# A change to a kernel

A Trainium2 kernel in raw Bass. Each change is traced through the code before it is run; then its result is given, and at the end why.

## The inputs

From the reference program:

~~~python
kernel_name = 'mk_gnn_preln_d4_gnn_r16_18b6f2'
~~~

The reference program's inputs, by name, type and shape:

~~~text
x: float32 [3125, 128]
src: int32 [100000]
dst: int32 [100000]
edge_attr_16: float32 [100000, 16]
edge_type_8: int32 [100000]
edge_weight: float32 [100000]
L0_gnn_W: float32 [128, 128]
L0_gnn_att_src: float32 [8, 16]
L0_gnn_att_dst: float32 [8, 16]
L0_gnn_bias: float32 [128]
L0_gnn_gamma: float32 [128]
L0_gnn_beta: float32 [128]
L1_gnn_comp1: float32 [8, 8]
L1_gnn_V1: float32 [8, 128, 128]
L1_gnn_bias1: float32 [128]
L1_gnn_comp2: float32 [8, 8]
L1_gnn_V2: float32 [8, 128, 128]
L1_gnn_bias2: float32 [128]
L2_gnn_Wq: float32 [128, 512]
L2_gnn_bq: float32 [512]
L2_gnn_Wk: float32 [128, 512]
L2_gnn_bk: float32 [512]
L2_gnn_Wv: float32 [128, 512]
L2_gnn_bv: float32 [512]
L2_gnn_Wskip: float32 [128, 128]
L2_gnn_bskip: float32 [128]
L2_gnn_Wbeta: float32 [384]
L2_gnn_gn_weight: float32 [128]
L2_gnn_gn_bias: float32 [128]
L2_gnn_gn_mean_scale: float32 [128]
L3_gnn_ee_w1: float32 [16, 128]
L3_gnn_ee_b1: float32 [128]
L3_gnn_ee_g1: float32 [128]
L3_gnn_ee_bb1: float32 [128]
L3_gnn_ee_w2: float32 [128, 128]
L3_gnn_ee_b2: float32 [128]
L3_gnn_mlp_w1: float32 [128, 128]
L3_gnn_mlp_b1: float32 [128]
L3_gnn_mlp_g1: float32 [128]
L3_gnn_mlp_bb1: float32 [128]
L3_gnn_mlp_w2: float32 [128, 128]
L3_gnn_mlp_b2: float32 [128]
L3_gnn_mlp_g2: float32 [128]
L3_gnn_mlp_bb2: float32 [128]
~~~

## The kernel

This version passes the check below. Parts that the changes do not touch are left out, as marked.

~~~python
from contextlib import ExitStack
import concourse.bass as bass
from concourse import mybir
F32 = mybir.dt.float32
I32 = mybir.dt.int32
ALU = mybir.AluOpType
ACT = mybir.ActivationFunctionType
AX_X = mybir.AxisListType.X
P = 128
N = 3125
E = 100000
D = 128
NT = -(-N // P)
NLAST = N - (NT - 1) * P
NP = NT * P
SUPER = 2 * P
ST = -(-E // SUPER)
SS = 416
K = 2 * SS
SETS = K // 8
NQ = 4
JB = 104
# ... lines 23 to 32 left out
PR = PC * PB
# ... lines 34 to 36 left out
NW = NT * D
ARENA = 30720
def build(nc, t, out):
    ctx = ExitStack()
    with ctx:
        def sb(name, shape, dt=F32):
            return ctx.enter_context(nc.sbuf_tensor(name, shape, dt))
        stage_sems = []
        def sem(name):
            stage_sems.append(nc.alloc_semaphore(name=name))
            return stage_sems[-1]
# ... lines 48 to 51 left out
        def dram(name, shape, dt=F32):
            return nc.dram_tensor(name, shape, dt, kind="Internal").ap()
        X = sb("X", [P, NW])
        H = sb("H", [P, NW])
        HT = sb("HT", [P, NP])
        idx_a = sb("idx_a", [P, PR], I32)
        idx_b = sb("idx_b", [P, PR], I32)
        idx_src, idx_row = idx_a[:, 0:K], idx_b[:, 0:2 * ST]
        idx_pair, npair = idx_a[:, 0:PR], idx_b[0:1, 0:PR]
        idx_last = idx_a[:, 0:2 * ST]
        drel = sb("drel", [P, K])
        wgt = sb("wgt", [P, K])
        pair_e = sb("pair_e", [P, PC], I32)
# ... lines 65 to 70 stand in the diff
        lastmask = sb("lastmask", [P, P])
        iota_row = sb("iota_row", [P, P])
        pidx = sb("pidx", [P, 1])
        small = sb("small", [P, 192])
        A = sb("arena", [P, ARENA])
# ... lines 76 to 81 stand in the diff
        tab_rel = dram("tab_rel", [NP * R_REL, D])
        tab_x = dram("tab_x", [NP, D])
        tab_h = dram("tab_h", [NP, D])
        tab_u = dram("tab_u", [TN4, P, P])
        c_rows = dram("c_rows", [4, NP])
        a_rows = dram("a_rows", [TN4, P])
        pair_key = dram("pair_key", [1, NB])
        pair_n = dram("pair_n", [PC, PB], I32)
        pair_nf = dram("pair_nf", [PC, PB])
        pair_d = dram("pair_d", [PR, P])
        pair_s = dram("pair_s", [PR, P])
# ... lines 93 to 98 stand in the diff
            return ap.unsqueeze(len(ap.shape)).to_broadcast(list(ap.shape) + [n])
        def bc_mid(ap, n):
            return ap.unsqueeze(1).to_broadcast([ap.shape[0], n, ap.shape[1]])
# ... lines 102 to 120 left out
        def node_view(dram_ap, full):
            if full:
                return dram_ap[0:(NT - 1) * P, :].rearrange("(t p) f -> p t f", p=P)
            return dram_ap[(NT - 1) * P:N, :]
        GROUPS = [(4 * g, min(4 * g + 4, NT)) for g in range(7)]
        def stage_norm(name, table=False, then=None):
# ... lines 127 to 131 left out
            with nc.Block() as block:
                if table:
                    @block.sync
                    def _(sp):
                        sp.dma_start(es, edge_sum).then_inc(s_e, 16)
                        sp.dma_start(idx_last, t["src_t"]).then_inc(s_ix, 16)
                        rows = tab_h.rearrange("(t p) f -> p t f", p=P)
                        for g, (a, b) in enumerate(GROUPS):
                            sp.wait_ge(s_h, g + 1)
                            sp.dma_start(rows[:, a:b, :], v3(H[:, a * D:b * D])).then_inc(s_o, 16)
# ... lines 142 to 177 left out
                def _(act):
                    if then:
                        then.scalar_first(act)
                    for g, (a, b) in enumerate(GROUPS):
                        act.wait_ge(s_cen, g + 1)
                        nc.scalar.activation(sq[:, a * D:b * D], H[:, a * D:b * D], ACT.Square).then_inc(s_sq, 1)
                    act.wait_ge(s_var, 1)
                    nc.scalar.activation(std, var, ACT.Sqrt).then_inc(s_std, 1)
                    if not table:
                        for g, (a, b) in enumerate(GROUPS):
                            act.wait_ge(s_t, g + 1)
                            nc.scalar.copy(HT[:, a * P:b * P], PS[:, a * P:b * P]).then_inc(s_te, 1)
# ... lines 190 to 220 left out
        def stage_begin():
            s_x, s_row, s_zero = sem("s_x"), sem("s_row"), sem("s_zero")
            s_iota, s_const, s_key, s_keyb = sem("s_iota"), sem("s_const"), sem("s_key"), sem("s_keyb")
            s_step, s_gath, s_slot, s_tp, s_nw, s_rows, s_nt = (
                sem(x) for x in ("s_step", "s_gath", "s_slot", "s_tp", "s_nw", "s_rows", "s_nt"))
# ... lines 226 to 237 left out
            sl = [A[:, 8192 + 1024 * i:8192 + 1024 * (i + 1)] for i in range(4)]
            s_cen, s_sq, s_var, s_std, s_h, s_t, s_te = (sem("n0" + x) for x in
                                                         ("_cen", "_sq", "_var", "_std", "_h", "_t", "_te"))
            s_w, s_mm, s_ev, s_st, s_tab, s_ad = (sem("g0_" + x) for x in ("w", "mm", "ev", "st", "tab", "ad"))
            o = 12288
            mu, lvar, std = A[:, o:o + NT], A[:, o + 32:o + 32 + NT], A[:, o + 64:o + 64 + NT]
            sq = A[:, o + 128:o + 128 + NW]
# ... lines 245 to 251 stand in the diff
            ad = A[:, 30464:30464 + NT * 8]
            with nc.Block() as block:
                @block.sync
                def _(sp):
                    sp.dma_start(last_i, t["dst"][:, SUPER - 1:SUPER].rearrange("s o -> o s"),
                                 allow_slow_non_contiguous=True).then_inc(s_row, 16)
                    sp.wait_ge(s_zero, 1)
                    sp.dma_start(v3(X[:, 0:(NT - 1) * D]), node_view(t["x"], True)).then_inc(s_x, 16)
                    sp.dma_start(X[0:NLAST, (NT - 1) * D:NW], node_view(t["x"], False)).then_inc(s_x, 16)
                    sp.dma_start(w, t["L0_gnn_W"]).then_inc(s_w, 16)
                    bcast_load(sp, asb, t["L0_gnn_att_src"].rearrange("h c -> (h c)")).then_inc(s_w, 16)
                    bcast_load(sp, adb, t["L0_gnn_att_dst"].rearrange("h c -> (h c)")).then_inc(s_w, 16)
# ... lines 264 to 266 left out
                    sp.dma_start(e_rows.rearrange("b p -> p b"), e_i[0:JB, :],
                                 allow_slow_non_contiguous=True).then_inc(s_nw, 16)
                    sp.wait_ge(s_nw, 32)
                    sp.dma_start(estep[:], e_rows.rearrange("b p -> (b p)").unsqueeze(0)).then_inc(s_nt, 16)
                    sp.dma_start(ntile[:], n_rows.rearrange("b p -> (b p)").unsqueeze(0)).then_inc(s_nt, 16)
                    sp.wait_ge(s_slot, 1)
                    sp.dma_start(drel_rows.rearrange("(b p) e -> p b e", p=JB),
# ... lines 274 to 282 stand in the diff
                def _(pool):
                    nc.gpsimd.iota(iota_i, [[1, P]], base=0, channel_multiplier=0)
                    nc.gpsimd.iota(pidx_i, [[1, 1]], base=0, channel_multiplier=1)
                    nc.gpsimd.iota(s_i, [[1, ST]], base=0, channel_multiplier=0)
                    nc.gpsimd.iota(j_i, [[JB, 4]], base=0, channel_multiplier=1).then_inc(s_iota, 1)
                    pool.wait_ge(s_const, 1)
                    nc.gpsimd.affine_select(out=ident[:], in_=ones[:], compare_op=ALU.is_equal, fill=0.0, base=0,
                                            pattern=[[-1, P]], channel_multiplier=1)
                    nc.gpsimd.affine_select(out=lastmask[:], in_=ones[:], compare_op=ALU.is_ge, fill=0.0,
                                            base=NLAST - 1, pattern=[[0, P]], channel_multiplier=-1).then_inc(s_const, 1)
                    pool.wait_ge(s_step, 1)
                    for n, name in enumerate(("dst", "src", "weight")):
                        for b in range(4):
                            o = raw[n][0:JB, b * SUPER:(b + 1) * SUPER]
                            pool.indirect_dma_start(
                                out=o if name == "weight" else o.bitcast(I32), out_offset=None, in_=t[name],
                                in_offset=bass.IndirectOffsetOnAxis(ap=e_i[0:JB, b:b + 1], axis=0)).then_inc(s_gath, 16)
                    pool.wait_ge(s_w, 48)
                    pool.wait_ge(s_ev, 7)
                    nc.gpsimd.tensor_tensor(v3(dsts), tab[:, :, 0:D], bc_mid(adb, NT), ALU.mult).then_inc(s_ad, 1)
                @block.scalar
                def _(act):
                    for g, (a, b) in enumerate(GROUPS):
                        act.wait_ge(s_cen, g + 1)
                        nc.scalar.activation(sq[:, a * D:b * D], H[:, a * D:b * D], ACT.Square).then_inc(s_sq, 1)
                    act.wait_ge(s_var, 1)
                    nc.scalar.activation(std, lvar, ACT.Sqrt).then_inc(s_std, 1)
                    for g, (a, b) in enumerate(GROUPS):
                        act.wait_ge(s_t, g + 1)
                        nc.scalar.copy(HT[:, a * P:b * P], PS[:, a * P:b * P]).then_inc(s_te, 1)
# ... lines 313 to 318 stand in the diff
                    dve.memset(X[:, (NT - 1) * D:NW], 0.0).then_inc(s_zero, 1)
                    dve.memset(ones[:], 1.0).then_inc(s_const, 1)
                    dve.wait_ge(s_iota, 1)
                    dve.tensor_copy(iota_row[:], iota_i)
# ... lines 323 to 328 stand in the diff
                    ch(dve.tensor_scalar(key, key, float(NT - 1), None, ALU.min))
                    dve.tensor_tensor(key, key, sidx_f, ALU.add).then_inc(s_key, 1)
# ... lines 331 to 367 left out
                    dve.wait_ge(s_ev, 7)
# ... lines 369 to 381 left out
                def _(pe):
                    pe.wait_ge(s_key, 1)
                    pe.wait_ge(s_const, 2)
                    nc.tensor.matmul(PS[:, 0:ST], ones[0:1, :], key, start=True, stop=True).then_inc(s_keyb, 1)
# ... lines 386 to 389 left out
                    for i, src in enumerate((sl[0], sl[1], raw[2])):
                        for g in range(2):
                            pe.wait_ge(s_ev, min(2 * i + g + 1, 7))
# ... lines 393 to 399 left out
        EDGE_W = [A[:, 29000 + D * i:29000 + D * (i + 1)] for i in range(3)]
        def stage_edges(table, edge_w):
            RG, GROUPS_N, W, WY = 16, -(-ST // 4), 2 * D + 1, D + 1
            ACC = A[:, 0:NT * W]
            o = 6432
            G = A[:, o:o + RG * 1024]
# ... lines 406 to 412 left out
            full = [sem(f"s2_g{q}") for q in range(RG)]
            landed = sem("s2_landed")
            attr_full = [sem(f"s2_at{q}") for q in range(NQ)]
            m_done, w_done, sum_done, add_done, z_done, r_done, s_ones, s_pos, s_ew = (
                sem("s2_" + x) for x in ("m", "w", "s", "a", "z", "r", "one", "pos", "ew"))
            with nc.Block() as block:
# ... lines 419 to 436 left out
                def _(pool):
                    for g in range(GROUPS_N):
                        if g >= RG:
                            pool.wait_ge(sum_done, 4 * (g - RG + 7))
                        for c in range(8 * g, min(8 * g + 8, 2 * ST)):
# ... lines 442 to 445 left out
                            ).then_inc(full[g % RG], 16)
                            if g and c == 8 * g + 2:
                                pool.wait_ge(full[(g - 1) % RG], 128 * ((g - 1) // RG + 1))
                                pool.sem_inc(landed, 1)
                    last = GROUPS_N - 1
                    pool.wait_ge(full[last % RG], 128 * (last // RG) + 16 * (2 * ST - 8 * last))
# ... lines 452 to 469 left out
                def _(pe):
# ... lines 471 to 481 left out
                    pe.wait_ge(s_pos, 3)
# ... lines 483 to 504 left out
                def _(dve):
# ... lines 506 to 511 left out
                    dve.tensor_scalar(pos, estep[:], 4 * RG - 1, None, ALU.bitwise_and).then_inc(s_pos, 1)
# ... lines 513 to 522 left out
                    for s in range(SETS):
# ... lines 524 to 526 left out
                        for u, n in enumerate(tiles):
                            ss = 4 * s + u
                            dve.wait_ge(sum_done, ss + 1)
                            for v, (lo, hi) in enumerate(((0, W // 2), (W // 2, W))):
                                if ss or v:
                                    dve.wait_ge(add_done, 2 * ss + v)
                                a = ACC[:, bass.ds(n * W + lo, hi - lo)]
                                dve.tensor_tensor(a, a, PS[:, u * 512 + lo:u * 512 + hi], ALU.add).then_inc(add_done, 1)
            return ACC
        def stage_gat(ad, aside):
            LAG, RG = 8, 12
            CH = SETS // 4
            RS, W = 5, 136
            B7 = PS[:, 3584:4096]
            EXP = [PS[:, 2560 + 512 * i:2816 + 512 * i] for i in range(2)]
            G = A[:, 256:256 + RG * 1088]
            o = 256 + RG * 1088
            DB = [A[:, o + 1024 * i:o + 1024 * (i + 1)] for i in range(2)]
            MT = [A[:, o + 2048 + 1024 * i:o + 3072 + 1024 * i] for i in range(2)]
            M = [A[:, o + 4096 + 1024 * i:o + 5120 + 1024 * i] for i in range(2)]
            ACC = A[:, o + 6144:o + 6144 + NT * W]
            o += 6144 + NT * W
            assert o <= 24576
            Y = [att[:, 1088 * i:1088 * (i + 1)].rearrange("p (k h c) -> p k h c", k=8, h=8) for i in range(2)]
# ... lines 551 to 557 left out
            e1 = [att[:, 4640 + 64 * i:4704 + 64 * i] for i in range(2)]
            o = 4768
            T33, L33, R33 = (att[0:2, o + 136 * i:o + 136 * i + 132] for i in range(3))
            o += 408
            F32_, LB, RB, PV, QV = (att[0:2, o + 128 * i:o + 128 * (i + 1)] for i in range(5))
            o += 640
            OH, BD = att[0:2, o:o + 128], att[0:2, o + 128:o + 136]
# ... lines 565 to 571 stand in the diff
            s_db = [sem(f"f_db{q}") for q in range(2)]
            s_kd = [sem(f"f_kd{q}") for q in range(2)]
            (mt_done, s_ab, mm_done, read_done, e_done, t1_done, x_done, mask_done, f_done, t2_done, r_done, d_ready,
             fx_done, pq_ready, t3_done, p_done, d_done, t4_done, ex_done, scale_done, m_done, y_done, sum_done,
             add_done, copy_done, s_row, w_done) = (sem("f_" + x) for x in (
                 "mt", "ab", "mm", "rd", "e", "t1", "x", "mask", "f", "t2", "r", "dr", "fx", "pr", "t3", "p", "d", "t4",
# ... lines 578 to 583 stand in the diff
                return (s // 4 - 1, s % 4) if 4 <= s < SETS + 4 else (None, None)
            with nc.Block() as block:
                @block.sync
                def _(sp):
                    def load_dst(s):
                        sp.dma_start(DB[s % 2], rows[0:1, s * 1024:(s + 1) * 1024].to_broadcast([P, 1024])
                                     ).then_inc(s_db[s % 2], 16)
                    def load_key(c):
# ... lines 592 to 597 stand in the diff
                                 allow_slow_non_contiguous=True).then_inc(s_row, 16)
                    sp.dma_start(kl, slots[:, P - 1:P].rearrange("c o -> o c").to_broadcast([2, K]),
                                 allow_slow_non_contiguous=True).then_inc(s_row, 16)
                    sp.dma_start(r0, drel_rows.rearrange("(c j) e -> c (j e)", j=16)[:, 0:1].rearrange("c o -> o c")
# ... lines 602 to 621 stand in the diff
                                in_offset=bass.IndirectOffsetOnAxis(ap=idx_src[:, 8 * s + k:8 * s + k + 1], axis=0)
                            ).then_inc(full[s % RG], 16)
                @block.scalar
                def _(act):
                    def onehots(s):
# ... lines 627 to 632 left out
                        nc.scalar.activation(MT[s % 2], MT[s % 2], ACT.Relu, bias=ones[:, 0:1], scale=-1.0
                                             ).then_inc(mt_done, 1)
                    def copy_weights(s):
                        act.wait_ge(ex_done, s // 4 + 1)
                        if s >= 2:
# ... lines 638 to 649 stand in the diff
                            if c:
                                act.wait_ge(d_done, c)
                            nc.scalar.copy(XS, B7[:, 128:384]).then_inc(x_done, 1)
                        elif b == 2:
                            act.wait_ge(d_ready, c + 1)
                            nc.scalar.activation(fx, dd, ACT.Exp, scale=flag(c)).then_inc(fx_done, 1)
                        elif b == 3:
                            act.wait_ge(t4_done, c + 1)
                            if c >= 2:
                                act.wait_ge(y_done, 4 * (c - 1))
                            nc.scalar.activation(EXP[c % 2], B7[:, 128:384], ACT.Exp).then_inc(w_done, 1)
# ... lines 661 to 666 stand in the diff
                    relation = aside.vector(dve)
                    dve.memset(ACC, 0.0).then_inc(add_done, 1)
                    def flags():
# ... lines 670 to 701 left out
                    def chain(c):
                        sl = slice(32 * c, 32 * c + 32)
# ... lines 704 to 741 left out
                    def add_up(s):
# ... lines 743 to 745 left out
                        for u, n in enumerate(tiles):
# ... lines 747 to 750 left out
                            dve.tensor_tensor(a, a, PS[:, b:b + W], ALU.add).then_inc(add_done, 1)
                    def weigh(s):
                        if s >= 2:
                            dve.wait_ge(sum_done, 4 * (s - 1))
                        for k in range(8):
                            ins = dve.tensor_scalar(M[s % 2][:, k * P:(k + 1) * P], iota_row[:],
                                                    drel[:, 8 * s + k:8 * s + k + 1], None, ALU.is_equal)
# ... lines 758 to 776 stand in the diff
                        dve.tensor_tensor(e3, B7[:, 0:64].rearrange("p (k h) -> p k h", h=8), g[:, :, D:D + 8], ALU.add
                                          ).then_inc(read_done, 1)
# ... lines 779 to 782 left out
                    for s in range(SETS + LAG + 1):
# ... lines 784 to 788 left out
                        if LAG <= s < SETS + LAG:
                            weigh(s - LAG)
                        if s > LAG:
# ... lines 792 to 797 stand in the diff
                def _(pe):
                    def score_products(s):
# ... lines 800 to 810 left out
                    def softmax_step(s):
# ... lines 812 to 822 left out
                        elif b == 1:
# ... lines 824 to 826 left out
                            nc.tensor.transpose(B7[0:2, 256:384], s3[:, :, P - 1], ident[:]).then_inc(t2_done, 1)
# ... lines 828 to 838 left out
                    def sums(s, half):
                        for u in range(2 * half, 2 * half + 2):
                            ss = 4 * s + u
                            if ss >= RS:
                                pe.wait_ge(add_done, ss - RS + 2)
                            b = (ss % RS) * 512
                            for g in range(2):
                                k = 2 * u + g
                                ins = nc.tensor.matmul(PS[:, b:b + W], M[s % 2][:, k * P:(k + 1) * P],
# ... lines 848 to 853 stand in the diff
                        if s >= SETS and step_of(s)[1] is not None:
                            softmax_step(s)
                        if s >= LAG:
                            pe.wait_ge(copy_done, s - LAG + 1)
                            pe.wait_ge(y_done, s - LAG + 1)
                            sums(s - LAG, 0)
                        if s < SETS and step_of(s)[1] is not None:
# ... lines 861 to 866 stand in the diff
            G = A[:, 0:RG * 1024]
            M = [att[:, 1024 * i:1024 * (i + 1)] for i in range(RM)]
            pos = HT[0:1, 2368:2368 + SS].bitcast(I32)
            first = A[:, 30208:30720]
            full = [sem(f"{name}_g{q}") for q in range(RG)]
            s_first, s_pos, m_done, sum_done = (sem(name + x) for x in ("_first", "_pos", "_m", "_s"))
            with nc.Block() as block:
                @block.sync
                def _(sp):
                    sp.dma_start(v3(first), bias.unsqueeze(0).unsqueeze(0).to_broadcast([P, 4, D])).then_inc(s_first, 16)
# ... lines 877 to 883 left out
                def _(pool):
                    for g in range(GROUPS_N):
                        if g >= RG:
                            pool.wait_ge(sum_done, g - RG + 7)
                        for c in range(8 * g, min(8 * g + 8, 2 * ST)):
# ... lines 889 to 892 left out
                            ).then_inc(full[g % RG], 16)
                @block.vector
                def _(dve):
                    parts = aside.vector(dve)
                    parts.update(plan.vector(dve))
                    dve.tensor_scalar(pos, estep[:], 4 * RG - 1, None, ALU.bitwise_and).then_inc(s_pos, 1)
# ... lines 899 to 910 left out
                def _(pe):
# ... lines 912 to 915 left out
                    pe.wait_ge(s_pos, 1)
                    for s in range(SETS):
# ... lines 918 to 922 left out
                        if s < GROUPS_N:
                            pe.wait_ge(full[s % RG], 128 * (s // RG) + 16 * min(8, 2 * ST - 8 * s))
# ... lines 925 to 932 left out
        def stage_last_sum(name, table):
            RG, RM, NS, GROUPS_N, QUADS = 16, 4, 8, -(-ST // 4), ST // 16
            G = A[:, 0:RG * 1024]
            o = RG * 1024
            SEL = [A[:, o + 512 * i:o + 512 * (i + 1)] for i in range(NS)]
# ... lines 938 to 961 stand in the diff
                q, v = s // 4 + 1, s % 4
                return [(q, c) for c in range(*((0, 8), (8, 16), (16, NT), (0, 0))[v])] if q < QUADS else []
            with nc.Block() as block:
                @block.sync
                def _(sp):
                    for q in range(QUADS):
                        if q >= 2:
                            sp.wait_ge(sel_act, NA * (q - 1))
                            sp.wait_ge(sel_dve, ND * (q - 1))
                        sp.dma_start(SRC[q % 2].rearrange("p (u e) -> p u e", u=4),
                                     last_src[q, :, 3, P:2 * P].unsqueeze(0).to_broadcast([P, 4, P])
                                     ).then_inc(s_src[q % 2], 16)
                @block.gpsimd
                def _(pool):
                    for g in range(GROUPS_N):
                        if g >= RG:
                            pool.wait_ge(sum_done, g - RG + 7)
                        for c in range(8 * g, 8 * g + gathers(g)):
# ... lines 980 to 983 left out
                            ).then_inc(full[g % RG], 16)
                @block.scalar
                def _(act):
                    def distance(j):
                        q, c = j // NA, ACT_TILES[j % NA]
                        if j % NA == 0:
                            act.wait_ge(s_src[q % 2], 16 * (q // 2 + 1))
                        if j >= 2:
                            act.wait_ge(sel_act, j - 1)
                        nc.scalar.activation(DIST[j % 2], SRC[q % 2], ACT.Abs, bias=away[:, c:c + 1]
                                             ).then_inc(dist_done, 1)
                    def select(j):
                        i = NT * (j // NA) + ACT_TILES[j % NA]
                        act.wait_ge(dist_done, j + 1)
                        if i >= NS:
                            act.wait_ge(pick_done, i - NS + 1)
                        nc.scalar.activation(SEL[i % NS], DIST[j % 2], ACT.Relu, bias=ones[:, 0:1], scale=-1.0
                                             ).then_inc(sel_act, 1)
                    def rows_out(q):
                        act.wait_ge(pick_done, NT * (q + 1))
                        nc.scalar.copy(ROWS_T, BANK).then_inc(rows_done, 1)
                    def rows_in(q):
                        act.wait_ge(turn_done, q + 1)
                        if 4 * q >= RG:
                            act.wait_ge(sum_done, 4 * q + 3 - RG + 7)
# ... lines 1009 to 1015 stand in the diff
                            distance(j + 1)
                        if j < NA * QUADS:
                            select(j)
                        if j >= NA + 1 and (j - 1) % NA == 0:
                            rows_out((j - 1) // NA - 1)
                        if j >= NA + 4 and (j - 4) % NA == 0:
# ... lines 1022 to 1031 stand in the diff
                        i = NT * q + c
                        if c == DVE_TILES[0]:
                            dve.wait_ge(s_src[q % 2], 16 * (q // 2 + 1))
                        if i >= NS:
                            dve.wait_ge(pick_done, i - NS + 1)
                        dve.tensor_scalar(SEL[i % NS], SRC[q % 2], node[:, c:c + 1], None, ALU.is_equal
                                          ).then_inc(sel_dve, 1)
# ... lines 1039 to 1052 left out
                def _(pe):
                    def pick(q, c):
                        i = NT * q + c
                        if c in DVE_TILES:
                            pe.wait_ge(sel_dve, ND * q + DVE_TILES.index(c) + 1)
                        else:
                            pe.wait_ge(sel_act, NA * q + ACT_TILES.index(c) + 1)
                        if c == 0 and q:
                            pe.wait_ge(made, q)
                        nc.tensor.matmul(BANK, H[:, c * D:(c + 1) * D], SEL[i % NS], start=(c == 0),
                                         stop=(c == NT - 1)).then_inc(pick_done, 1)
                    def turn(q):
                        pe.wait_ge(rows_done, q + 1)
                        for u in range(4):
                            ins = nc.tensor.transpose(BANK[:, u * P:(u + 1) * P], ROWS_T[:, u * P:(u + 1) * P], ident[:])
                        ins.then_inc(turn_done, 1)
# ... lines 1069 to 1074 left out
                    pe.wait_ge(s_pos, 1)
                    for s in range(SETS):
# ... lines 1077 to 1083 left out
                        if s % 4 == 0 and s // 4 < QUADS:
                            pe.wait_ge(made, s // 4 + 1)
                        if s < GROUPS_N:
                            pe.wait_ge(full[s % RG], 16 * sum(gathers(g) for g in range(s % RG, s + 1, RG)))
# ... lines 1088 to 1095 left out
        def bn_vector(dve, ch, Z, gamma, beta, v, mean_scale=None, by_group=None):
# ... lines 1097 to 1118 left out
        def bn_sems(name):
            return tuple(sem(f"{name}_bn{x}") for x in ("z", "cen", "sq", "sum", "var", "std"))
# ... lines 1121 to 1131 left out
        def stage_gat_end(ACC):
# ... lines 1133 to 1138 left out
            bias, gam, bet, mean, var, std = (A[:, o + D * i:o + D * (i + 1)] for i in range(6))
            with nc.Block() as block:
                @block.sync
                def _(sp):
                    bcast_load(sp, bias, t["L0_gnn_bias"]).then_inc(s_w, 16)
# ... lines 1144 to 1146 left out
                def _(dve):
# ... lines 1148 to 1155 left out
                    for a, b in GROUPS:
                        z = v3(Z[:, a * D:b * D])
                        dve.tensor_tensor(z, z, bc_mid(bias, b - a), ALU.add).then_inc(bn[0], 1)
# ... lines 1159 to 1178 left out
        class RelTable:
            def __init__(self, name, i, base, beside=None, ahead=None):
                self.i, self.beside, self.ahead = i, beside, ahead
                self.s_w, self.s_mm, self.s_ea, self.s_ev = (sem(name + x) for x in ("_w", "_mm", "_ea", "_ev"))
# ... lines 1183 to 1185 left out
            def sync(self, sp, s_h):
# ... lines 1187 to 1190 left out
                for a in range(NT):
                    sp.wait_ge(self.s_ea, a + 1)
                    sp.wait_ge(self.s_ev, a + 1)
# ... lines 1194 to 1207 left out
            def vector(self, dve):
                for a in range(NT):
# ... lines 1210 to 1215 left out
                    dve.tensor_copy(self.tb[a % 4][:, 0:512], PS[:, b:b + 512]).then_inc(self.s_ev, 1)
            def scalar(self, act):
                for a in range(NT):
# ... lines 1219 to 1222 left out
                    nc.scalar.copy(self.tb[a % 4][:, 512:1024], PS[:, b:b + 512]).then_inc(self.s_ea, 1)
# ... lines 1224 to 1261 left out
        def stage_edge_sum(name, ACC, base):
# ... lines 1263 to 1266 left out
            w2, b2, bias = EDGE_W
# ... lines 1268 to 1312 left out
        class Queries:
# ... lines 1314 to 1384 left out
            def scalar_first(self, act):
                o, scale = 3584, -(float(D) ** -0.5)
# ... lines 1387 to 1418 left out
            def scalar(self, act):
                for g in range(7):
# ... lines 1421 to 1428 left out
                    nc.scalar.activation(self.crow[:, 512 * g:512 * g + n], PS[0:4, 3584:3584 + n], ACT.Identity,
                                         bias=self.beta).then_inc(self.s_ce, 1)
# ... lines 1431 to 1439 left out
        def stage_attention():
            NG, RG, RU, W = PR // 4, 12, 6, 129
            ACC = A[:, 0:TN4 * W]
            o = TN4 * W
            G = A[:, o:o + RG * 4 * W]
# ... lines 1445 to 1466 left out
            full = [sem(f"a_g{q}") for q in range(RG)]
# ... lines 1468 to 1473 left out
            rows = pair_d.rearrange("j e -> (j e)").unsqueeze(0)
            with nc.Block() as block:
# ... lines 1476 to 1505 left out
                def _(pe):
# ... lines 1507 to 1512 left out
                    def turn(g):
                        pe.wait_ge(full[g % RG], 64 * (g // RG + 1))
                        if g >= 2:
                            pe.wait_ge(xt_done, g - 1)
                        for u in range(4):
                            o, b = ((g % RG) * 4 + u) * W, (g % 2) * 512 + u * P
                            ins = nc.tensor.transpose(PS[:, b:b + P], G[:, o:o + D], ident[:])
                        ins.then_inc(turn_done, 1)
# ... lines 1521 to 1561 left out
                def _(act):
# ... lines 1563 to 1578 left out
                    def weights(g):
# ... lines 1580 to 1582 left out
                        for u in range(4):
                            ins = nc.scalar.activation(PT[g % 2][:, u * P:(u + 1) * P], T[g % 2][:, u, 0:P], ACT.Exp,
                                                       bias=rr[g % 4][:, 2 * u + 1:2 * u + 2], scale=-1.0)
# ... lines 1586 to 1861 left out
        class PairRows:
# ... lines 1863 to 1867 left out
            def gpsimd(self, pool):
                for name, raw in (("dst", self.di), ("src", self.si)):
                    rows = t[name].rearrange("s (g e) -> (s g) e", g=2)
# ... lines 1871 to 2023 left out
        def stage_mlp(Z):
# ... lines 2025 to 2030 left out
            b, gam, bet, nmean, var, std, scale, shift = ([A[:, o + 8 * i + j:o + 8 * i + j + 1] for i in range(2)]
# ... lines 2032 to 2037 left out
            with nc.Block() as block:
                @block.sync
                def _(sp):
# ... lines 2041 to 2045 left out
                    rows = node_view(out, True)
# ... lines 2047 to 2067 left out
                def _(act):
# ... lines 2069 to 2072 left out
                    for i in range(2):
# ... lines 2074 to 2084 left out
                        for g, (lo, hi) in enumerate(cols):
                            nc.scalar.activation((R if i else HT)[:, lo:hi], Y[i][:, lo:hi], ACT.Relu, bias=shift[i],
                                                 scale=scale[i]).then_inc(s_z[i], 1)
# ... lines 2088 to 2139 left out
def kernel(x, src, dst, edge_attr_16, edge_type_8, edge_weight, **weights):
# ... lines 2141 to 2146 left out
    def rows(a, fill):
# ... lines 2148 to 2172 left out
~~~

## The check

Each version is built for the chip and then run in the instruction-level simulator with its race detector on. The run must end, and the outputs must be finite and agree with the reference within bounds. A version can fail by a data race, a semaphore race, a deadlock, NaN or inf, wrong values, a read of memory that it has not written, or a refusal by the build. The simulator fills memory that was never written with NaN and refuses most reads of bytes that still belong to an earlier tile. The race detector takes semaphore waits and drains, with what follows from them, as order. Queue order serves between TensorE's matmuls and transposes, except in the row-tile case below; on another engine it does not order a compute instruction's write after an earlier compute instruction's read, whatever the distance. It also counts as data races, when nothing orders them, two engines on one PSUM bank and 32-partition quadrant, reads included; two matmuls from different row tiles of one tiling mode into one bank and quadrant; and two Pool instructions in which different Q7 cores both read or both write the same 16 partitions, the cores being counted from each operand's start partition. A wait on an engine's compute instruction covers its earlier compute instructions. Most reads of SBUF or PSUM bytes last written under another tensor's name are refused, padding included.

## Change 1, to the kernel above

~~~diff
--- before.py
+++ after.py
@@ -65,6 +65,7 @@
         pair_base = sb("pair_base", [P, PC])
         ntile = sb("ntile", [1, SS], I32)
         estep = sb("estep", [1, SS], I32)
+        extra = sb("extra", [P, 1216])
         att = sb("att", [P, K * 8])
         ident = sb("ident", [P, P])
         ones = sb("ones", [P, P])
@@ -76,6 +77,7 @@
         PS = ctx.enter_context(nc.psum_tensor("PS", [P, 4096], F32))
         drel_rows = dram("drel_rows", [SS, SUPER])
         key_rows = dram("key_rows", [SS, SUPER])
+        src_rows = dram("src_rows", [SS, SUPER])
         n_rows = dram("n_rows", [4, JB], I32)
         e_rows = dram("e_rows", [4, JB], I32)
         tab0 = dram("tab0", [NP, 136])
@@ -93,6 +95,11 @@
         edge_sum = dram("edge_sum", [P, NW])
         rel_w = dram("rel_w", [2, P, R_REL * D])
         EW = small[0:17, 0:D]
+        asb, node, away = extra[:, 0:D], extra[:, D:D + NT], extra[:, D + 32:D + 32 + NT]
+        DIST = [extra[:, 192 + 512 * i:704 + 512 * i] for i in range(2)]
+        ACT_TILES = [c for c in range(NT) if c % 3 < 2]
+        DVE_TILES = [c for c in range(NT) if c % 3 == 2]
+        NA, ND = len(ACT_TILES), len(DVE_TILES)
         def v3(ap, n=D):
             return ap.rearrange("p (t f) -> p t f", f=n)
         def bc_in(ap, n):
@@ -245,7 +252,7 @@
             o += 128 + NW
             tab = A[:, o:o + NT * 136].rearrange("p (t f) -> p t f", f=136)
             o += NT * 136 + 8
-            w, asb, adb = A[:, o:o + D], A[:, o + D:o + 2 * D], A[:, o + 2 * D:o + 3 * D]
+            w, adb = A[:, o:o + D], A[:, o + 2 * D:o + 3 * D]
             o += 3 * D
             srcs, dsts = A[:, o:o + NW], A[:, o + NW:o + 2 * NW]
             assert o + 2 * NW <= 30464
@@ -274,9 +281,11 @@
                                  sl[0][0:JB, :].rearrange("p (b e) -> p b e", b=4)).then_inc(s_rows, 16)
                     sp.dma_start(key_rows.rearrange("(b p) e -> p b e", p=JB),
                                  sl[3][0:JB, :].rearrange("p (b e) -> p b e", b=4)).then_inc(s_rows, 16)
+                    sp.dma_start(src_rows.rearrange("(b p) e -> p b e", p=JB),
+                                 sl[1][0:JB, :].rearrange("p (b e) -> p b e", b=4)).then_inc(s_rows, 16)
                     sp.wait_ge(s_st, 1)
                     sp.dma_start(tab0.rearrange("(t p) f -> p t f", p=P), tab).then_inc(s_tab, 16)
-                    sp.wait_ge(s_rows, 32)
+                    sp.wait_ge(s_rows, 48)
                     sp.wait_ge(s_nt, 32)
                     sp.wait_ge(s_tab, 16)
                 @block.gpsimd
@@ -313,6 +322,8 @@
                     for g, (a, b) in enumerate(GROUPS):
                         act.wait_ge(s_mm, g + 1)
                         nc.scalar.copy(tab[:, a:b, 0:D], v3(PS[:, a * D:b * D])).then_inc(s_ev, 1)
+                    act.wait_ge(s_ev, 7)
+                    nc.scalar.copy(v3(X[:]), tab[:, :, 0:D])
                 @block.vector
                 def _(dve):
                     ch = Chain("c_setup", dve)
@@ -323,6 +334,8 @@
                     dve.tensor_copy(jf, j_i)
                     dve.tensor_copy(sidx_f, s_i)
                     ch(dve.tensor_copy(pidx[:], pidx_i))
+                    ch(dve.tensor_scalar(node, iota_row[:, 0:NT], float(P), pidx[:, 0:1], ALU.mult, ALU.add))
+                    dve.tensor_scalar(away, node, -1.0, None, ALU.mult)
                     dve.wait_ge(s_row, 16)
                     ch(dve.tensor_scalar(tile_i, last_i, 7, None, ALU.arith_shift_right))
                     ch(dve.tensor_copy(key, tile_i))
@@ -565,7 +578,16 @@
             mx, dd, fx = (att[0:2, o + 136 + 4 * i:o + 140 + 4 * i] for i in range(3))
             delta = att[0:2, o + 148:o + 150]
             r0 = att[0:2, o + 152:o + 152 + CH]
-            assert o + 200 <= 6656
+            assert o + 200 <= 6080
+            NS, QUADS = 4, SETS // 8
+            SEL = [H[:, 512 * i:512 * (i + 1)] for i in range(NS)]
+            SRC = [H[:, 2048 + 512 * i:2560 + 512 * i] for i in range(2)]
+            ROWS_T, WS = att[:, 6080:6592], idx_b[:, 0:P].bitcast(F32)
+            HALF = [PS[:, 2816 + 512 * i:3072 + 512 * i] for i in range(2)]
+            quad_src = src_rows.rearrange("(m u v) e -> m u v e", u=4, v=8)
+            s_src = [sem(f"f_src{q}") for q in range(2)]
+            dist_done, sel_act, sel_dve, pick_done, rows_done, turned, freed, made, s_ws, s_keep = (
+                sem("f_" + x) for x in ("dist", "sela", "seld", "pick", "rows", "turned", "freed", "made", "ws", "keep"))
             kf, kl, cont = (HT[0:2, K * i:K * (i + 1)] for i in range(3))
             link, back = A[0:2, 28800:28800 + K], A[0:2, 29632:29632 + K]
             full = [sem(f"f_g{q}") for q in range(RG)]
@@ -578,6 +600,15 @@
                  "ex", "sc", "m", "y", "sum", "add", "cp", "row", "w"))
             rows = drel_rows.rearrange("j e -> (j e)").unsqueeze(0)
             slots = key_rows.rearrange("j (g e) -> (j g) e", g=2)
+            def picked(s):
+                return s >= 8 and s % 2 == 1
+            def landed_count(s):
+                return sum(112 if picked(v) else 128 for v in range(s % RG, s + 1, RG))
+            def chunks(s):
+                q, v = s // 8 + 1, s % 8
+                return [(q, c) for c in range(min(4 * v, NT), min(4 * v + 4, NT))] if q < QUADS else []
+            def act_chunks(s):
+                return [NA * (q - 1) + ACT_TILES.index(c) for q, c in chunks(s) if c in ACT_TILES] if s < SETS else []
             def flag(c):
                 return kf[:, 32 * c:32 * c + 1]
             def step_of(s):
@@ -592,6 +623,10 @@
                         for h in range(4):
                             sp.dma_start(KEY[c % 2][32 * h:32 * h + 32, :], slots[32 * c:32 * c + 32, :]
                                          ).then_inc(s_kd[c % 2], 16)
+                    def load_src(q):
+                        sp.dma_start(SRC[q % 2].rearrange("p (u e) -> p u e", u=4),
+                                     quad_src[q, :, 7, P:2 * P].unsqueeze(0).to_broadcast([P, 4, P])
+                                     ).then_inc(s_src[q % 2], 16)
                     load_dst(0)
                     load_dst(1)
                     sp.dma_start(kf, slots[:, 0:1].rearrange("c o -> o c").to_broadcast([2, K]),
@@ -602,20 +637,35 @@
                                  .to_broadcast([2, CH]), allow_slow_non_contiguous=True).then_inc(s_row, 16)
                     load_key(0)
                     load_key(1)
+                    sp.dma_start(tab_h.rearrange("(t p) f -> p t f", p=P), v3(H[:])).then_inc(s_keep, 16)
+                    sp.wait_ge(s_keep, 16)
+                    load_src(1)
+                    load_src(2)
                     aside.loads(sp)
                     for s in range(2, SETS):
                         sp.wait_ge(mt_done, s - 1)
                         load_dst(s)
+                        if s % 8 == 1 and 3 <= s // 8 + 1 < QUADS:
+                            q = s // 8 + 1
+                            sp.wait_ge(sel_act, NA * (q - 2))
+                            sp.wait_ge(sel_dve, ND * (q - 2))
+                            load_src(q)
                         if s % 4 == 3 and 2 <= s // 4 < CH:
                             sp.wait_ge(d_done, s // 4 - 1)
                             load_key(s // 4)
                     aside.stores(sp)
+                    sp.wait_ge(pick_done, NT * (QUADS - 1))
+                    sp.wait_ge(sel_act, NA * (QUADS - 1))
+                    sp.dma_start(v3(X[:, 0:(NT - 1) * D]), node_view(t["x"], True)).then_inc(s_keep, 16)
+                    sp.dma_start(X[0:NLAST, (NT - 1) * D:NW], node_view(t["x"], False)).then_inc(s_keep, 16)
+                    sp.dma_start(v3(H[:]), tab_h.rearrange("(t p) f -> p t f", p=P)).then_inc(s_keep, 16)
+                    sp.wait_ge(s_keep, 64)
                 @block.gpsimd
                 def _(pool):
                     for s in range(SETS):
                         if s >= RG:
                             pool.wait_ge(y_done, s - RG + 1)
-                        for k in range(8):
+                        for k in range(7 if picked(s) else 8):
                             o = ((s % RG) * 8 + k) * 136
                             pool.indirect_dma_start(
                                 out=G[:, o:o + 136], out_offset=None, in_=tab0,
@@ -638,12 +688,46 @@
                             act.wait_ge(sum_done, 4 * (s - 1))
                         w = EX[s // 4 % 2].rearrange("p (h j) -> p j h", j=32)[:, 8 * (s % 4):8 * (s % 4) + 8, :]
                         nc.scalar.copy(Y[s % 2][:, :, :, 16], w).then_inc(copy_done, 1)
+                    def distance(j):
+                        q, c = j // NA + 1, ACT_TILES[j % NA]
+                        if j % NA == 0:
+                            act.wait_ge(s_src[q % 2], 16 * ((q + 1) // 2))
+                        if j >= 2:
+                            act.wait_ge(sel_act, j - 1)
+                        nc.scalar.activation(DIST[j % 2], SRC[q % 2], ACT.Abs, bias=away[:, c:c + 1]
+                                             ).then_inc(dist_done, 1)
+                    def select(j):
+                        i = NT * (j // NA) + ACT_TILES[j % NA]
+                        act.wait_ge(dist_done, j + 1)
+                        if i >= NS:
+                            act.wait_ge(pick_done, i - NS + 1)
+                        nc.scalar.activation(SEL[i % NS], DIST[j % 2], ACT.Relu, bias=ones[:, 0:1], scale=-1.0
+                                             ).then_inc(sel_act, 1)
+                    def rows_out(q):
+                        act.wait_ge(pick_done, NT * q)
+                        for h in range(2):
+                            ins = nc.scalar.copy(ROWS_T[:, 256 * h:256 * (h + 1)], HALF[h])
+                        ins.then_inc(rows_done, 1)
+                    def rows_back(q):
+                        act.wait_ge(turned, q)
+                        for h in range(2):
+                            ins = nc.scalar.copy(ROWS_T[:, 256 * h:256 * (h + 1)], HALF[h])
+                        ins.then_inc(freed, 1)
+                    def row_in(s):
+                        q, u = s // 8, s % 8 // 2
+                        act.wait_ge(freed, q)
+                        if s >= RG:
+                            act.wait_ge(y_done, s - RG + 1)
+                        o = ((s % RG) * 8 + 7) * 136
+                        nc.scalar.copy(G[:, o:o + D], ROWS_T[:, u * P:(u + 1) * P]).then_inc(made, 1)
                     onehots(0)
                     for s in range(SETS + LAG):
                         if s + 1 < SETS:
                             onehots(s + 1)
                         if s >= LAG:
                             copy_weights(s - LAG)
+                        if s % 8 == 7 and s < SETS - 8:
+                            rows_out(s // 8 + 1)
                         c, b = step_of(s)
                         if b == 0:
                             act.wait_ge(t1_done, c + 1)
@@ -661,6 +745,17 @@
                             if c >= 2:
                                 act.wait_ge(copy_done, 4 * (c - 1))
                             nc.scalar.activation(EX[c % 2], B7[:, 128:384], ACT.Exp).then_inc(ex_done, 1)
+                        mine = act_chunks(s)
+                        for n, j in enumerate(mine):
+                            if n == 0:
+                                distance(j)
+                            if n + 1 < len(mine):
+                                distance(mine[n + 1])
+                            select(j)
+                        if s % 8 == 7 and s < SETS - 8:
+                            rows_back(s // 8 + 1)
+                        if s + 2 < SETS and picked(s + 2):
+                            row_in(s + 2)
                 @block.vector
                 def _(dve):
                     ch = Chain("f_c", dve)
@@ -758,19 +853,35 @@
                         ins.then_inc(m_done, 1)
                         c, q = s // 4, s % 4
                         dve.wait_ge(w_done, c + 1)
-                        dve.wait_ge(full[s % RG], 128 * (s // RG + 1))
+                        dve.wait_ge(full[s % RG], landed_count(s))
                         w = EXP[c % 2].rearrange("p (h j) -> p j h", j=32)[:, 8 * q:8 * q + 8, :]
                         g = G[:, (s % RG) * 1088:(s % RG + 1) * 1088].rearrange("p (k f) -> p k f", f=136)
                         dve.tensor_tensor(Y[s % 2][:, :, :, 0:16],
                                           g[:, :, 0:D].rearrange("p k (h c) -> p k h c", h=8), bc_in(w, 16), ALU.mult
                                           ).then_inc(y_done, 1)
+                    def select(q, c):
+                        i = NT * (q - 1) + c
+                        if c == DVE_TILES[0]:
+                            dve.wait_ge(s_src[q % 2], 16 * ((q + 1) // 2))
+                        if i >= NS:
+                            dve.wait_ge(pick_done, i - NS + 1)
+                        dve.tensor_scalar(SEL[i % NS], SRC[q % 2], node[:, c:c + 1], None, ALU.is_equal
+                                          ).then_inc(sel_dve, 1)
                     def scores(s):
                         c, q = s // 4, s % 4
                         if c >= 2:
                             dve.wait_ge(t1_done, c - 1)
-                        dve.wait_ge(full[s % RG], 128 * (s // RG + 1))
+                        g = G[:, (s % RG) * 1088:(s % RG + 1) * 1088].rearrange("p (k f) -> p k f", f=136)
+                        if picked(s):
+                            n = s // 2 - 3
+                            dve.wait_ge(made, n)
+                            dve.tensor_tensor(WS, g[:, 7, 0:D], asb, ALU.mult).then_inc(s_ws, 1)
+                            dve.wait_ge(s_ws, 2 * n - 1)
+                            dve.tensor_reduce(g[:, 7, D:D + 8], WS.rearrange("p (h c) -> p h c", c=16), AX_X, ALU.add
+                                              ).then_inc(s_ws, 1)
+                            dve.wait_ge(s_ws, 2 * n)
+                        dve.wait_ge(full[s % RG], landed_count(s))
                         dve.wait_ge(mm_done, s + 1)
-                        g = G[:, (s % RG) * 1088:(s % RG + 1) * 1088].rearrange("p (k f) -> p k f", f=136)
                         e3 = e1[s % 2].rearrange("p (k h) -> p k h", h=8)
                         if s >= 2:
                             dve.wait_ge(e_done, s - 1)
@@ -792,6 +903,9 @@
                             add_up(s - LAG - 1)
                         if s < SETS:
                             scores(s)
+                            for q, n in chunks(s):
+                                if n in DVE_TILES:
+                                    select(q, n)
                         if s in (20, 40, 60, 80):
                             relation[s // 20 - 1]()
                 @block.tensor
@@ -848,6 +962,24 @@
                                                        Y[s % 2][:, k, :, :].rearrange("p h c -> p (h c)"),
                                                        start=(g == 0), stop=(g == 1))
                             ins.then_inc(sum_done, 1)
+                    def pick(q, c):
+                        i = NT * (q - 1) + c
+                        if c in DVE_TILES:
+                            pe.wait_ge(sel_dve, ND * (q - 1) + DVE_TILES.index(c) + 1)
+                        else:
+                            pe.wait_ge(sel_act, NA * (q - 1) + ACT_TILES.index(c) + 1)
+                        if c == 0 and q > 1:
+                            pe.wait_ge(freed, q - 1)
+                        for h in range(2):
+                            ins = nc.tensor.matmul(HALF[h], X[:, c * D:(c + 1) * D], SEL[i % NS][:, 256 * h:256 * (h + 1)],
+                                                   start=(c == 0), stop=(c == NT - 1))
+                        ins.then_inc(pick_done, 1)
+                    def turn(q):
+                        pe.wait_ge(rows_done, q)
+                        for u in range(4):
+                            ins = nc.tensor.transpose(HALF[u // 2][:, u % 2 * P:u % 2 * P + P],
+                                                      ROWS_T[:, u * P:(u + 1) * P], ident[:])
+                        ins.then_inc(turned, 1)
                     for s in range(SETS + LAG):
                         if s < SETS:
                             score_products(s)
@@ -861,6 +993,11 @@
                             softmax_step(s)
                         if s >= LAG:
                             sums(s - LAG, 1)
+                        if s < SETS:
+                            for q, c in chunks(s):
+                                pick(q, c)
+                            if s % 8 == 7 and s // 8 + 1 < QUADS:
+                                turn(s // 8 + 1)
             return ACC
         def stage_sum(name, table, bias, aside, plan):
             RG, RM, GROUPS_N = 16, 4, -(-ST // 4)
@@ -938,24 +1075,19 @@
             o += 512 * NS
             SRC = [A[:, o + 512 * i:o + 512 * (i + 1)].bitcast(I32) for i in range(2)]
             o += 1024
-            DIST = [A[:, o + 512 * i:o + 512 * (i + 1)] for i in range(2)]
-            o += 1024
-            ROWS_T, node, away = A[:, o:o + 512], A[:, o + 512:o + 512 + NT], A[:, o + 544:o + 544 + NT]
+            ROWS_T = A[:, o:o + 512]
             zeros = A[:, 30208:30720]
-            assert o + 544 + NT <= 30208
+            assert o + 512 <= 30208
             BANK = PS[:, 3584:4096]
             M = [att[:, 1024 * i:1024 * (i + 1)] for i in range(RM)]
             pos = HT[0:1, 2368:2368 + SS].bitcast(I32)
             last_src = t["src"][0:16 * QUADS].rearrange("(q u v) e -> q u v e", u=4, v=4)
             full = [sem(f"{name}_g{q}") for q in range(RG)]
             s_src = [sem(f"{name}_src{q}") for q in range(2)]
-            s_pos, s_node = sem(name + "_pos"), sem(name + "_node")
+            s_pos = sem(name + "_pos")
             m_done, sum_done, s_zero = sem(name + "_m"), sem(name + "_s"), sem(name + "_z")
             sel_act, sel_dve, pick_done, rows_done, turn_done, made, dist_done = (
                 sem(name + x) for x in ("_sela", "_seld", "_pick", "_rows", "_turn", "_made", "_dist"))
-            ACT_TILES = [c for c in range(NT) if c % 3 < 2]
-            DVE_TILES = [c for c in range(NT) if c % 3 == 2]
-            NA, ND = len(ACT_TILES), len(DVE_TILES)
             def gathers(g):
                 return 7 if g < 4 * QUADS else min(8, 2 * ST - 8 * g)
             def chunks(s):
@@ -1009,7 +1141,6 @@
                         o = (4 * q % RG) * 1024
                         nc.scalar.copy(G[:, o:o + 4096].rearrange("p (g k) -> p g k", g=4)[:, :, 7 * D:8 * D], v3(BANK)
                                        ).then_inc(made, 1)
-                    act.wait_ge(s_node, 2)
                     distance(0)
                     for j in range(NA * QUADS + 5):
                         if j + 1 < NA * QUADS:
@@ -1022,10 +1153,6 @@
                             rows_in((j - 4) // NA - 1)
                 @block.vector
                 def _(dve):
-                    dve.tensor_scalar(node, iota_row[:, 0:NT], float(P), pidx[:, 0:1], ALU.mult, ALU.add
-                                      ).then_inc(s_node, 1)
-                    dve.wait_ge(s_node, 1)
-                    dve.tensor_scalar(away, node, -1.0, None, ALU.mult).then_inc(s_node, 1)
                     dve.memset(zeros, 0.0).then_inc(s_zero, 1)
                     dve.tensor_scalar(pos, estep[:], 4 * RG - 1, None, ALU.bitwise_and).then_inc(s_pos, 1)
                     def select(q, c):
~~~

### Trace

1. Hunks in order.
- New SBUF tensor `extra` [P,1216]; new DRAM `src_rows`.
- `asb`, `node`, `away`, `DIST` become views of `extra`; the tile lists move to the top.
- `asb` leaves the arena.
- stage_begin sync stores `sl[1]` to `src_rows`; the `s_rows` wait goes 32 to 48.
- ACT copies `tab[:, :, 0:D]` into X after `s_ev` 7.
- DVE writes `node`, `away`.
- stage_gat: `SEL`, `SRC` in H, `ROWS_T` in att[6080:6592], `WS` in `idx_b`, `HALF` = PS[2816:3072], PS[3328:3584]; new semaphores; helpers `picked`, `landed_count`, `chunks`, `act_chunks`.
- Sync: `load_src`, H saved to `tab_h`, X and H restored at the end (`s_keep`).
- Pool gathers 7 rows when `picked(s)`.
- ACT: `distance`, `select`, `rows_out`, `rows_back`, `row_in`.
- DVE: `landed_count` waits, `select`, score columns of slot 7.
- PE: `pick`, `turn`.
- stage_last_sum drops its own `DIST`, `node`, `away`, `s_node`.

2. Constants. SETS = 104, QUADS = 13, NT = 25, NA = 17, ND = 8, NS = 4, RG = 12, LAG = 8. `extra` ends at 704+512 = 1216. `SRC[1]` ends at 3072, inside H's 3200. SBUF grows 4864 bytes; PR, PC are left out, so no total is formed.

3. PSUM banks. `EXP[0]` = PS[2560:2816] and `HALF[0]` = PS[2816:3072] both lie in bank 5 (2560 to 3071). `EXP[1]` = PS[3072:3328] and `HALF[1]` = PS[3328:3584] both lie in bank 6. All span 128 partitions. The Trainium skill, "PSUM — Partial Sum Buffer", states that two engines on one bank and quadrant collide even at disjoint columns, reads included. Old users: ACT writes `EXP[c % 2]` at b == 3; DVE reads it in `weigh`. New users: PE `pick`, `turn`; ACT `rows_out`, `rows_back`. Each pairing of two different engines needs a semaphore order.

4. ACT write of EXP against PE picks. `step_of(s)` gives b == 3 first at s = 7, c = 0: `activation(EXP[0], ...)`, bank 5. At s = 7 `chunks` is empty (v = 7). ACT at s = 7 runs `rows_out(1)` first, waiting `pick_done` 25, so all picks of quad 1 precede. But `turn(1)` at PE's s = 7 writes `HALF[0]` after only `pe.wait_ge(rows_done, q)`; `rows_done` is raised by `rows_out(1)`, before the EXP write in ACT's queue. Before `turn` PE runs `softmax_step(7)`, whose waits are left out. The EXP write waits `t4_done` 1, presumably from that step, so it follows that step; `turn(1)` follows it directly on PE with no further wait. Could `softmax_step(7)` wait on `w_done`? The EXP activation reads B7 after `t4_done`; whether `t4_done` is raised in PE's step 7 or earlier is in left-out lines. If raised at step 7, nothing printed between it and `turn(1)` orders the transposes against the EXP write: s = 7 < LAG has no `sums`. Both touch bank 5.

5. The same pairing at s = 11, c = 1: ACT writes `EXP[1]`, bank 6. PE picks at s = 10: `chunks(10)` is q = 2, tiles 8 to 11. `pick(2, 11)` (11 % 3 = 2) waits `sel_dve`; it writes both halves. ACT's last wait on `pick_done` before the EXP write: its s = 10 selects have tiles 9, 10, i = 34, 35, wait `pick_done` 32, covering picks through tile 6. `t4_done` 2, if from PE step 11, covers the s = 10 picks. At s = 11 PE picks tiles 12 to 15; `pick(2, 12)` waits `sel_act` for tile 12, which ACT issues after the EXP write, and a wait covers earlier instructions. So this trip can close.

6. DVE read of EXP against PE picks. `weigh(s - 8)` reads `EXP[c % 2]` and raises `y_done`. PE at step s waits `pe.wait_ge(y_done, s - LAG + 1)` before `sums`, so `weigh(s - 8)` precedes the picks of step s. The other direction: do picks of step s finish before `weigh(s - 7)` at DVE step s+1? Take s = 8: PE picks q = 2, tiles 0 to 3, i = 25 to 28, banks 5 and 6. DVE at step 8 runs `select(2, 2)`, i = 27, waiting `pick_done` 24. At step 9 `weigh(1)` waits `w_done` 1 and `full[1]` 128; `sum_done` is waited only for s >= 2. It reads `EXP[0]`, bank 5. `w_done` 1 came from ACT's step 7. `pick(2, 2)` waits on `select(2, 2)`, so it runs right when DVE moves to step 9. Lines 784 to 788 at the head of the DVE loop are left out (they call `chain`); a PE result of step 9 could be waited there only on some values of b. `add_up` comes after `weigh`, and `scores(8)` waits `mm_done` 9, from `score_products(8)`, issued before the picks of step 8.

7. A middle trip, s = 41 to 42. `chunks(41)`: q = 6, tiles 4 to 7, i = 129 to 132. DVE's `select(6, 5)`, i = 130, waits `pick_done` 127, before these picks. `weigh(34)` at DVE step 42 waits `sum_done` 4·33 = 132, i.e. `sums(32, ·)`, PE step 40, issued before even the picks of step 40. It waits `w_done` 9 (c = 8, written at ACT step 39) and `full`. It reads `EXP[0]`, bank 5, while `pick(6, 5..7)` write `HALF[0]` in bank 5. No printed wait orders them, and the pattern recurs on seven of every eight steps. This is a PSUM bank conflict between TensorE and VectorE.

8. DVE read against ACT `rows_out`/`rows_back`. `rows_back(2)` at ACT step 15 reads both banks after `turned` 2; `weigh(8)` at DVE step 16 waits `w_done` 3, raised at ACT step 15 before `rows_back`. Two readers in bank 5 with no order: a second conflict of the same kind.

9. Deadlock? `rows_out(1)` waits `pick_done` 25; the last pick (step 6, tile 24, ACT tile) needs ACT's step-6 select, already issued. `row_in(9)` at ACT step 7 follows `rows_back(1)`; `scores(9)` waits `made` 9//2−3 = 1, matching. Last: s = 103, n = 48 = 12·4. Within step 0, i < 4 needs no `pick_done`; step 1's i = 4 needs `pick_done` 1. No cycle shows.

10. Counts. `landed_count(9)` = 112; `landed_count(21)` = 224. `s_src[1]`: q = 1 waits 16, q = 3 waits 32. `load_src(3)` at s = 17 waits `sel_act` 17, yet quad 3 is selected from s = 16, whose `distance` waits `s_src[1]` 32. Sync at s = 17 first waits `mt_done` 16, i.e. `onehots(15)`, issued at ACT step 14; ACT step 16 needs `onehots(17)` first, and that needs `load_dst(17)`, which precedes `load_src(3)`. Both loads issue after `mt_done` 16, so no cycle forms. `s_keep` ends at 16+48 = 64.

11. Remaining places. `node` to `away` is chained by `ch`. The copy into X waits `s_ev` 7; X's readers in stage_begin are left out. `distance(j)` reuse of `DIST` is held by `sel_act` j−1. `WS` rewrite follows `s_ws` 2n. `ROWS_T` rewrite in `rows_out(q+1)` after `row_in` reads on ACT lacks a direct wait and depends on `made` passing through `y_done` and `sum_done`; this comes later than step 6.

12. Weighing. No printed operand is illegal and no cycle appears. The earliest fault is shared use of banks 5 and 6: `turn(1)` against the `EXP[0]` write at step 7 is possible, and picks against `weigh` from step 8 on have no ordering line among those printed. The forecast is a data race.

Verdict before the run: it fails with a data race (chance of passing: 7 in 100).

### Result

The version failed with a data race.

~~~text
PsumBankConflict: PSUM bank conflict (core 0): Activation WRITE(PS) and the earlier PE WRITE(PS) both use PSUM bank 5, partitions 0-31, and nothing orders them: the earlier instruction is PE instruction #200 and engine Activation is only synchronized with PE instructions through #198.
Prior Instruction I-15866 :  PE Matmult out=[dt.float32@PS_set+2944:[[4096, 128], [1, 128]]] in=[dt.float32@ident_set:[[128, 128], [1, 128]], dt.float32@att_set+6208:[[6656, 128], [1, 128]]] start_tensor_calc=True stop_tensor_calc=True is_transpose=True tile_size=(128, 128) tile_position=(0, 0) 
Current Instruction I-3386 : ACT Activation wait:S[f_t4]>=1 out=[dt.float32@PS_set+2560:[[4096, 128], [1, 256]]] in=[dt.float32@PS_set+3712:[[4096, 128], [1, 256]], 0, 1, 0] func=ActivationFunctionType.Exp  update:S[f_w]++1
~~~

## Trying a fix

Step 4 found this fault: `turn(1)` writes PS+2944 in `HALF[0]` while the `EXP[0]` activation at PS+2560, waiting only `f_t4` 1, writes bank 5. PE #200 lies past the synchronized #198. Steps 6 to 8 share the slip, so `HALF` needs its own bank.

~~~diff
--- before.py
+++ after.py
@@ -550,5 +550,5 @@
             LAG, RG = 8, 12
             CH = SETS // 4
-            RS, W = 5, 136
+            RS, W = 4, 136
             B7 = PS[:, 3584:4096]
             EXP = [PS[:, 2560 + 512 * i:2816 + 512 * i] for i in range(2)]
@@ -584,5 +584,5 @@
             SRC = [H[:, 2048 + 512 * i:2560 + 512 * i] for i in range(2)]
             ROWS_T, WS = att[:, 6080:6592], idx_b[:, 0:P].bitcast(F32)
-            HALF = [PS[:, 2816 + 512 * i:3072 + 512 * i] for i in range(2)]
+            HALF = [PS[:, 2048 + 256 * i:2304 + 256 * i] for i in range(2)]
             quad_src = src_rows.rearrange("(m u v) e -> m u v e", u=4, v=8)
             s_src = [sem(f"f_src{q}") for q in range(2)]
@@ -971,8 +971,6 @@
                         if c == 0 and q > 1:
                             pe.wait_ge(freed, q - 1)
-                        for h in range(2):
-                            ins = nc.tensor.matmul(HALF[h], X[:, c * D:(c + 1) * D], SEL[i % NS][:, 256 * h:256 * (h + 1)],
-                                                   start=(c == 0), stop=(c == NT - 1))
-                        ins.then_inc(pick_done, 1)
+                        nc.tensor.matmul(PS[:, 2048:2560], X[:, c * D:(c + 1) * D], SEL[i % NS], start=(c == 0),
+                                         stop=(c == NT - 1)).then_inc(pick_done, 1)
                     def turn(q):
                         pe.wait_ge(rows_done, q)
~~~

With `RS` 4 the sums keep banks 0 to 3 and `HALF` alone holds bank 4, ordered by `pick_done`, `rows_done`, `turned` and `freed`. One 512-column matmul avoids two open groups clearing each other's bits. `sums` now waits for adds of the previous set, which follow `weigh` without needing this step's sums. The risks are a left-out `add_up` line that likely uses `RS`, and hidden faults such as `WS` over `idx_row`. A pass is likelier than not. Chance of passing: 72 in 100.

The patched version passed the check.

The run confirms that the pair is gone and that no other fault shows in the patched version in the simulator; the patched version was not run on a chip. The patch cures the fault and keeps the picking. It gives up the fifth bank of the sums ring, so each sum waits for one later add. The forecast guessed that the left-out `add_up` lines use `RS`; the pass bears that out. That `HALF` alone holds bank 4 also rests on left-out lines, such as those of `aside`. The conflicts of steps 6 to 8 were never reported by a run.

## Why change 1 failed

The rule is in the Trainium skill, "PSUM — Partial Sum Buffer": two engines on one bank and quadrant collide even at disjoint columns. The free columns beside `EXP` therefore need an order against every user of `EXP`, and `rows_done` is raised before the Exp.

The Exp line also stands in the passing kernel. It was protected there because no printed TensorE instruction wrote bank 5; the sums used banks 0 to 4.

A chip would be harmed when the two overlap in time: that page reports a collision error and mostly dropped ScalarE writes (not run).

The trace in hindsight. Steps 3 and 4 decided it, naming the reported pair. Step 4 guessed from left-out lines that `t4_done` 1 comes just before `turn(1)`; synchronization through #198 makes that likely. Step 12 called the pair only "possible".

Step 11 is false: "depends on `made` passing through `y_done` and `sum_done`". That `y_done` comes at DVE step 8q+15, after `rows_out(q+1)` at ACT step 8q+7. The order comes from `pick_done`: the pick of tile 24 waits on `sel_act` from ACT step 8q+6, after the last `row_in` at 8q+5.

Steps 5 to 8 rested partly on left-out waits. The patched version keeps the counts of steps 9 and 10 and ends.

To carry over. When a change places a new PSUM buffer in the free columns of a bank already in use, divide each offset by 512 and list every engine that touches that bank and quadrant. Accesses by two different engines need an order by semaphores, direct or through other waits, even at disjoint columns.
